# A change to a kernel

A Trainium2 kernel in raw Bass. Each change is traced through the code before it is run; then its result is given, and at the end why.

## The inputs

The reference program's inputs, by name, type and shape:

~~~text
L0_attn_x: float32 [16, 512, 256]
L0_attn_Wr: float32 [256, 256]
L0_attn_Wk: float32 [256, 256]
L0_attn_Wv: float32 [256, 256]
L0_attn_Wo: float32 [256, 256]
L0_attn_W1: float32 [1024, 256]
L0_attn_b1: float32 [1024]
L0_attn_W2: float32 [256, 1024]
L0_attn_b2: float32 [256]
L0_attn_ln1_g: float32 [256]
L0_attn_ln1_b: float32 [256]
L0_attn_ln2_g: float32 [256]
L0_attn_ln2_b: float32 [256]
L0_ffn_We: float32 [8, 256, 256]
L0_ffn_be: float32 [8, 256]
L0_ffn_Wg: float32 [256, 8]
L0_ffn_bg: float32 [8]
~~~

## The kernel

This version passes the check below. Parts that the changes do not touch are left out, as marked.

~~~python
from contextlib import ExitStack
import concourse.bass as bass
from concourse import mybir
F32 = mybir.dt.float32
F32R = mybir.dt.float32r
U32 = mybir.dt.uint32
ALU = mybir.AluOpType
ACT = mybir.ActivationFunctionType
P = 128
B, T, D, F, E = 16, 512, 256, 1024, 8
STEPS = 16
N = STEPS * B
CHUNKS = T // STEPS
TILES = N // P
DK = D // P
FK = F // P
RKV_TILES = 3 * DK
EPS = 1e-5
THRESHOLD = 2.0
DECAY = 0.9
COL_H1 = RKV_TILES * B
COL_H2 = COL_H1 + FK * B
COLS = COL_H2 + DK * B
LAG_X = -2
LAG_RKV = -1
LAG_Y = 1
LAG_S = 3
LAG_Z = 5
LAG_M = 6
LAG_F = 7
LIF_BEATS = CHUNKS + 4
FIRST_STEADY = LAG_F
LAST_FULL = CHUNKS - 1 + LAG_Y
LAST_BEAT = CHUNKS - 1 + LAG_F
C_B1, C_B2, C_G1, C_BE1 = 0, FK, FK + DK, FK + 2 * DK
C_BG = C_BE1 + DK
C_IOTA = C_BG + TILES * E
C_ID = C_IOTA + E
C_G2 = C_ID + P
C_BE2 = C_G2 + D
C_BEXP = C_BE2 + TILES * D
C_ALL = C_BEXP + D
PIECE = DK * D
PIECE0 = DK * (D + E)
W1_PIECES = DK * F // PIECE
W2_PIECES = FK * D // PIECE
PIECES = W1_PIECES + W2_PIECES + E
RAW_SLOTS = 4
TERM_SLOTS = E - 2
ROW_HH, ROW_LH, ROW_HL = 0, 32, 64
STACK = ROW_HL + E
STEADY = dict(y=(0, 1, 2, 3, 4), z_sum=5, spikes_h1=7, fin_sum=5,
              gate=(6, 7, 8, 9, 12, 13, 14, 14, 15, 16, 18, 20), add_e0=(18, 22),
              ln1_sum=7, ln1_stats=(8, 9), ln1_aggr=10, ln1_norm=13, x1_low=19,
              ln2_stats=(11, 12), ln2_aggr=13, ln2_scale=(16, 17), ln2_add=19,
              ln3_stats=20, ln3_aggr=21, ln3_shift=24, x3_low=30,
              fin_add=24, fin_stats=25, fin_aggr=26, fin_shift=28)
FILL = dict(z_sum=-1, y=(-1,) * 5, spikes_h1=-1, fin_sum=-1,
            gate=(4, 5, 6, 7, 9, 10, 10, 11, 12, 13, 17, 18), add_e0=(14, 15),
            ln1_sum=2, ln1_stats=(3, 4), ln1_aggr=5, ln1_norm=9, x1_low=15,
            ln2_stats=(0, 1), ln2_aggr=2, ln2_scale=(6, 7), ln2_add=8,
            ln3_stats=9, ln3_aggr=10, ln3_shift=16, x3_low=31,
            fin_add=24, fin_stats=25, fin_aggr=26, fin_shift=31)
DRAIN = dict(z_sum=-1, y=(-1,) * 5, spikes_h1=-1, fin_sum=-1,
             gate=(-1, 0, 1, 2, 3, 4, 5, 6, 6, 7, 12, 13), add_e0=(11, 12),
             ln1_sum=-1, ln1_stats=(-1, -1), ln1_aggr=-1, ln1_norm=4, x1_low=-1,
             ln2_stats=(0, 1), ln2_aggr=2, ln2_scale=(2, 5), ln2_add=8,
             ln3_stats=9, ln3_aggr=10, ln3_shift=14, x3_low=26,
             fin_add=15, fin_stats=16, fin_aggr=17, fin_shift=22)
class Beat:
    def __init__(self, k):
        self.k = k
    @property
    def edge(self):
        return self.k < FIRST_STEADY or self.k > LAST_FULL
    @property
    def halves(self):
        return self.k < LAG_Z
    @property
    def dve_spikes(self):
        return FK if self.edge else 0
    def value(self, per, lag, add=0):
        return per * (self.k - lag) + add
    def has(self, lag):
        return 0 <= self.k - lag < CHUNKS + (lag == LAG_X)
    def lif(self):
        return 0 <= self.k < LIF_BEATS
    def chunk(self, lag):
        return self.value(1, lag)
    def slot(self, lag, slots):
        return (self.k - lag) % slots
    def fills(self, add=0):
        done = lambda lag: min(max(self.k - lag, 0), CHUNKS)
        return 3 * done(LAG_RKV) + 4 * done(LAG_Y) + done(LAG_S) + add
    def w2_fills(self):
        return self.fills(-4 if Beat(self.k - 1).has(LAG_Y) else 0)
    def loads(self, lag, slots):
        return 16 * ((self.k - lag) // slots + 1)
def some(n):
    return n > 0
def build(nc, x_T, x_tok, w_rkv, w_o, w_1, w_2, w_e0, w_e, consts, out):
    with ExitStack() as ctx:
        def sb(name, shape, dt=F32):
            return ctx.enter_context(nc.sbuf_tensor(name, shape, dt))
        def sem(name):
            return ctx.enter_context(nc.semaphore(name))
# ... lines 107 to 111 left out
        we0_hi, we0_lo = sb("we0_hi", [P, PIECE0], F32R), sb("we0_lo", [P, PIECE0], F32R)
        we_hi, we_lo = sb("we_hi", [P, E - 1, PIECE], F32R), sb("we_lo", [P, E - 1, PIECE], F32R)
        cst = sb("cst", [P, C_ALL])
        ident = cst[:, C_ID:C_ID + P]
# ... lines 116 to 120 left out
        U = sb("U", [P, 2, STEPS, COLS])
        V = sb("V", [P, COLS])
# ... lines 123 to 136 left out
        x3_hi, x3_lo = sb("x3_hi", [P, 2, DK, N], F32R), sb("x3_lo", [P, 2, DK, N], F32R)
        term = sb("term", [P, TERM_SLOTS, PIECE0])
        odd_sum = sb("odd_sum", [P, 2, TILES, D])
        acc = sb("acc", [P, 2, TILES, D])
        res = sb("res", [P, TILES, D])
# ... lines 142 to 147 left out
        gate_b = sb("gate_b", [P, TILES, E])
        gate = sb("gate", [P, 2, TILES, E])
        gate_parts = sb("gate_parts", [P, TILES, STACK], F32R)
        gate_T = sb("gate_T", [STACK, TILES, P], F32R)
# ... lines 152 to 156 left out
        ps_proj = ctx.enter_context(nc.psum_tensor("ps_proj", [P, 2, 2, N], F32))
        ps_attn = ctx.enter_context(nc.psum_tensor("ps_attn", [P, 2, 256], F32))
        ps_zx = ctx.enter_context(nc.psum_tensor("ps_zx", [P, 2, 256], F32))
        ps_e0 = ctx.enter_context(nc.psum_tensor("ps_e0", [P, TILES, 512], F32))
        ps_e = ctx.enter_context(nc.psum_tensor("ps_e", [P, 2, TILES, D], F32))
# ... lines 162 to 173 left out
        proj_filled, proj_read = sem("proj_filled"), sem("proj_read")
# ... lines 175 to 177 left out
        x1_hi_ready, x1_lo_ready = sem("x1_hi_ready"), sem("x1_lo_ready")
        s1_ready = sem("s1_ready")
        z_ready, zT_done, xb_ready = sem("z_ready"), sem("zT_done"), sem("xb_ready")
        ln2_steps, ln3_steps = sem("ln2_steps"), sem("ln3_steps")
        x3T_done, x3_hi_ready, x3_lo_ready = sem("x3T_done"), sem("x3_hi_ready"), sem("x3_lo_ready")
        rstd_ready = [sem(f"rstd_ready{i}") for i in range(4)]
        e0_done, expert_done = sem("e0_done"), sem("expert_done")
        gate_steps, gexp_ready = sem("gate_steps"), sem("gexp_ready")
        gateT_done, gateT_ready, bias_done = sem("gateT_done"), sem("gateT_ready"), sem("bias_done")
        e0_added, term_ready = sem("e0_added"), sem("term_ready")
        even_added, odd_added = sem("even_added"), sem("odd_added")
        fin_steps, x3_ready, res_ready = sem("fin_steps"), sem("x3_ready"), sem("res_ready")
        Y_STEPS, LN1_STEPS, LN2_STEPS, LN3_STEPS, GATE_STEPS, FIN_STEPS = 6, 7, 8, 5, 17, 7
        ADDED = 16 * (E // 2 - 1)
        GATES_DONE = 15
        def pieces_of(p):
            if p < W1_PIECES:
                s = slice(p * PIECE, (p + 1) * PIECE)
                return w_1[:, s], w1_hi[:, s], w1_lo[:, s], PIECE
            p -= W1_PIECES
            if p < W2_PIECES:
                s = slice(p * PIECE, (p + 1) * PIECE)
                return w_2[:, s], w2_hi[:, s], w2_lo[:, s], PIECE
            p -= W2_PIECES
            if p == 0:
                return w_e0, we0_hi[:, :], we0_lo[:, :], PIECE0
            return w_e[p - 1], we_hi[:, p - 1, :], we_lo[:, p - 1, :], PIECE
        def pieces_in(k):
            per = {-1: range(0, 4), 0: range(4, 8), 1: range(8, 11), 2: range(11, 14), 3: range(14, 16)}
            return per.get(k, range(0))
        def run_beats(beat):
            for k in range(LAG_X, LAST_BEAT + 1):
                beat(Beat(k))
        block = ctx.enter_context(nc.Block())
        @block.sync
        def _(sp):
            def load_xt(b):
                if some(b.value(1, LAG_X + 1)):
                    sp.wait_ge(x_lo_ready, b.value(1, LAG_X + 1))
                s = b.slot(LAG_X, 2)
                sp.dma_start(xt[:, s], x_T[b.chunk(LAG_X)]).then_inc(xt_loaded[s], 16)
            def beat(b):
# ... lines 220 to 226 left out
                for p in pieces_in(b.k):
                    src, _, _, n = pieces_of(p)
                    if some(p - RAW_SLOTS + 1):
                        sp.wait_ge(split_lo, p - RAW_SLOTS + 1)
                    sp.dma_start(term[:, p % RAW_SLOTS, 0:n], src).then_inc(raw_loaded[p % RAW_SLOTS], 16)
                if b.has(LAG_Y - 1):
                    if some(b.value(LN1_STEPS, LAG_Y, 1)):
# ... lines 234 to 242 left out
        def _(pe):
            def split_product(dst, parts):
                mm, n = None, 3 * len(parts)
                i = 0
                for a_hi, a_lo, b_hi, b_lo in parts:
                    for lhs, rhs in ((a_hi, b_hi), (a_lo, b_hi), (a_hi, b_lo)):
                        mm = pe.matmul(dst, lhs, rhs, start=(i == 0), stop=(i == n - 1))
                        i += 1
                return mm
            def proj_bank(b, fill):
                if some(b.fills(fill - 1)):
                    pe.wait_ge(proj_read, b.fills(fill - 1))
                return b.fills(fill) % 2
            def rkv(b, f):
                if f == 0:
                    pe.wait_ge(x_lo_ready, b.value(1, LAG_RKV, 1))
                if b.k == LAG_RKV:
                    pe.wait_ge(wrkv_lo_ready, f + 1)
                bank = proj_bank(b, f)
                for e in range(2):
                    def cols(k):
                        c = k * D + e * P
                        return slice(c, c + P)
                    mm = split_product(ps_proj[:, bank, e, :],
                                       [(wrkv_hi[:, f, cols(k)], wrkv_lo[:, f, cols(k)], x_hi[:, k, :], x_lo[:, k, :])
                                        for k in range(DK)])
                mm.then_inc(proj_filled, 1)
            def attn(b):
                pe.wait_ge(y_steps, b.value(Y_STEPS, LAG_Y, Y_STEPS))
                if some(b.value(DK, LAG_Y)):
                    pe.wait_ge(x1_ready, b.value(DK, LAG_Y))
                if some(b.value(1, LAG_M)):
                    pe.wait_ge(gateT_ready, b.value(1, LAG_M))
                for j in range(TILES):
                    for k in range(DK):
                        mm = pe.matmul(ps_attn[:, j, :], y[:, k * N + j * P:k * N + (j + 1) * P],
                                       wo[:, k, :], start=(k == 0), stop=(k == DK - 1))
                mm.then_inc(attn_done, 1)
            def transpose4(dst, src_tile, done):
                for i in range(2):
                    for j in range(2):
                        mm = pe.transpose(dst[:, i, j * P:(j + 1) * P], src_tile(i, j), ident)
                mm.then_inc(done, 1)
            def w2(b, fill):
                bank = proj_bank(b, fill)
                pe.wait_ge(s1_ready, b.value(FK, LAG_S, FK))
                for e in range(DK):
                    for ft in range(FK):
                        for part, wp in enumerate((w2_hi, w2_lo)):
                            c = ft * D + e * P
                            mm = pe.matmul(ps_proj[:, bank, e, :], wp[:, c:c + P], s1[:, ft, :],
                                           start=(ft == 0 and part == 0), stop=(ft == FK - 1 and part == 1))
                mm.then_inc(proj_filled, 1)
            def w1(b, fill0):
                for f in range(4):
                    bank = proj_bank(b, fill0 + f)
                    def cols(k, e):
                        c = k * F + (2 * f + e) * P
                        return slice(c, c + P)
                    for e in range(2):
                        for k in range(DK):
                            if f == 0 and e == 0:
                                pe.wait_ge(x1_hi_ready, b.value(DK, LAG_Y, k + 1))
                            for wp in (w1_hi, w1_lo):
                                pe.matmul(ps_proj[:, bank, e, :], wp[:, cols(k, e)], x1_hi[:, k, :],
                                          start=(k == 0 and wp is w1_hi), stop=False)
                        for k in range(DK):
                            if f == 0 and e == 0:
                                pe.wait_ge(x1_lo_ready, b.value(DK, LAG_Y, k + 1))
                            mm = pe.matmul(ps_proj[:, bank, e, :], w1_hi[:, cols(k, e)], x1_lo[:, k, :],
                                           start=False, stop=(k == DK - 1))
                    mm.then_inc(proj_filled, 1)
            def x3_tile(b, lag, k, j):
                s = b.slot(lag, 2)
                return x3_hi[:, s, k, j * P:(j + 1) * P], x3_lo[:, s, k, j * P:(j + 1) * P]
            def expert0(b):
                pe.wait_ge(x3_lo_ready, b.value(1, LAG_M, 1))
                if some(b.value(2, LAG_M)):
                    pe.wait_ge(e0_added, b.value(2, LAG_M))
                for j in range(TILES):
                    mm = split_product(ps_e0[:, j, 0:D + E],
                                       [(*x3_tile(b, LAG_M, k, j), we0_hi[:, k * (D + E):(k + 1) * (D + E)],
                                         we0_lo[:, k * (D + E):(k + 1) * (D + E)]) for k in range(DK)])
                mm.then_inc(e0_done, 1)
            def expert(b, e):
                if some(b.value(E - 1, LAG_M, e - 2)):
                    pe.wait_ge(term_ready, b.value(E - 1, LAG_M, e - 2))
                bank = (b.slot(LAG_M, 2) * (E - 1) + e - 1) % 2
                for j in range(TILES):
                    mm = split_product(ps_e[:, bank, j, :],
                                       [(*x3_tile(b, LAG_M, k, j), we_hi[:, e - 1, k * D:(k + 1) * D],
                                         we_lo[:, e - 1, k * D:(k + 1) * D]) for k in range(DK)])
                mm.then_inc(expert_done, 1)
            def gates_T(b):
                pe.wait_ge(gate_steps, b.value(GATE_STEPS, LAG_M, GATE_STEPS))
                for j in range(TILES):
                    mm = pe.transpose(ps_attn[0:STACK, j, 0:P], gate_parts[:, j, :].bitcast(F32), ident)
                mm.then_inc(gateT_done, 1)
            def biases(b):
                pe.wait_ge(gateT_ready, b.value(1, LAG_M, 1))
                if b.has(LAG_Z):
                    pe.wait_ge(x3_lo_ready, b.value(1, LAG_Z, 1))
                if b.k == LAG_M:
                    pe.wait_ge(bias_lo_ready, 1)
                for j in range(TILES):
                    mm = pe.matmul(ps_zx[:, j, :], gate_T[:, j, :], bias_stack[:], start=True, stop=True)
                mm.then_inc(bias_done, 1)
            def z_T(b):
                pe.wait_ge(z_ready, b.value(2, LAG_Z, 2))
                if b.has(LAG_F):
                    pe.wait_ge(fin_steps, b.value(FIN_STEPS, LAG_F, 1))
                transpose4(ps_zx, lambda j, k: z[:, k, j * P:(j + 1) * P], zT_done)
            def beat(b):
# ... lines 356 to 372 left out
                if b.has(LAG_M) and b.k == LAG_M:
                    pe.wait_ge(split_lo, PIECES)
                    expert0(b)
                fill = 0
                if b.has(LAG_RKV):
                    for f in range(3):
                        if f == 2 or edge:
                            rkv(b, f)
                    fill += 3
                if b.has(LAG_S):
                    if b.k == LAG_S:
                        pe.wait_ge(split_lo, W1_PIECES + W2_PIECES)
                    w2(b, fill)
                    fill += 1
                if b.has(LAG_Y):
                    pe.wait_ge(ln1_steps, b.value(LN1_STEPS, LAG_Y, LN1_STEPS))
                    transpose4(ps_attn, lambda k, j: x1n[:, j, k * P:(k + 1) * P], x1T_done)
                if b.has(LAG_M):
                    for e in (1, 2, 3):
                        expert(b, e)
                if b.has(LAG_Y):
                    if b.k == LAG_Y:
                        pe.wait_ge(split_lo, W1_PIECES)
                    w1(b, fill)
                if b.has(LAG_M):
                    expert(b, 4)
                if b.has(LAG_Z):
                    pe.wait_ge(x3_ready, b.value(1, LAG_Z, 1))
                    transpose4(ps_zx, lambda k, j: x3[:, j, k * P:(k + 1) * P], x3T_done)
                if b.has(LAG_M):
                    gates_T(b)
                    for e in (5, 6, 7):
                        expert(b, e)
                    biases(b)
            run_beats(beat)
        @block.scalar
        def _(act):
            def copy(out_, in_):
                return nc.scalar.activation(out_, in_, ACT.Identity)
            def to_lif(b, fill, col, tiles, bias):
                bank = b.fills(fill) % 2
                dst = U[:, (b.k + 1) % 2, :, :]
                act.wait_ge(proj_filled, b.fills(fill + 1))
                if bias is None:
                    v = dst[:, :, col:col + tiles * B].rearrange("p t (g b) -> p g t b", b=B)
                    copy(v, ps_proj[:, bank, 0:tiles, :].rearrange("p g (t b) -> p g t b", b=B)).then_inc(proj_read, 1)
                    return
                for e in range(tiles):
                    last = nc.scalar.activation(dst[:, :, col + e * B:col + (e + 1) * B],
                                                ps_proj[:, bank, e, :].rearrange("p (t b) -> p t b", b=B),
                                                ACT.Identity, bias=cst[:, bias + e:bias + e + 1])
                last.then_inc(proj_read, 1)
            def read_x1(b):
                slot = b.slot(LAG_Y, 4)
                act.wait_ge(x1T_done, b.value(1, LAG_Y, 1))
                if some(b.value(2, LAG_Y + 4, 2)):
                    act.wait_ge(z_ready, b.value(2, LAG_Y + 4, 2))
                if some(b.fills()):
                    act.wait_ge(proj_filled, b.fills())
                for k in range(DK):
                    if k == 1 and b.has(LAG_M):
                        read_expert(b, 1)
                    for dst, done in ((x1_hi[:], x1_hi_ready), (x1[:, slot], x1_ready)):
                        nc.scalar.activation(dst[:, k, :], ps_attn[:, k, :], ACT.Identity,
                                             bias=cst[:, C_BE1 + k:C_BE1 + k + 1],
                                             scale=cst[:, C_G1 + k:C_G1 + k + 1]).then_inc(done, 1)
            def read_expert(b, e):
                act.wait_ge(expert_done, b.value(E - 1, LAG_M, e))
                if e == 1:
                    dst = odd_sum[:, b.slot(LAG_M, 2)].rearrange("p j d -> p (j d)")
                    if some(b.value(FIN_STEPS, LAG_M + 1)):
                        act.wait_ge(fin_steps, b.value(FIN_STEPS, LAG_M + 1))
                else:
                    dst = term[:, e - 2, 0:PIECE]
                    if some(b.value(ADDED, LAG_M + 1, 16 * (e // 2))):
                        act.wait_ge(odd_added if e % 2 else even_added, b.value(ADDED, LAG_M + 1, 16 * (e // 2)))
                if e == 1:
                    act.wait_ge(gate_steps, b.value(GATE_STEPS, LAG_M, GATES_DONE))
                bank = (b.slot(LAG_M, 2) * (E - 1) + e - 1) % 2
                for j in range(TILES):
                    last = nc.scalar.activation(dst[:, j * D:(j + 1) * D], ps_e[:, bank, j, :],
                                                ACT.Identity, scale=gate[:, b.slot(LAG_M, 2), j, e:e + 1])
                last.then_inc(term_ready, 1)
            def split_x(b):
                act.wait_ge(xt_loaded[b.slot(LAG_X, 2)], b.loads(LAG_X, 2))
                if b.has(LAG_RKV):
                    act.wait_ge(proj_filled, b.fills(3))
                copy(x_hi[:], xt[:, b.slot(LAG_X, 2)]).then_inc(x_hi_ready, 1)
            def normalised(ln, dst, src):
                for j in range(TILES):
                    last = nc.scalar.activation(dst[:, j, :], src[:, j, :], ACT.Identity,
                                                bias=shift[ln][:, j:j + 1], scale=rstd[ln][:, j:j + 1])
                return last
            def norm_x3(b):
                act.wait_ge(ln3_steps, b.value(LN3_STEPS, LAG_Z, LN3_STEPS))
                if b.has(LAG_M):
                    act.wait_ge(e0_added, b.value(2, LAG_M, 2))
                if some(b.value(1, LAG_Z)):
                    act.wait_ge(x3T_done, b.value(1, LAG_Z))
                normalised(2, x3, w).then_inc(x3_ready, 1)
            def beat(b):
                if b.k == LAG_M:
                    act.wait_ge(split_lo, PIECES)
                fill = 0
                if b.has(LAG_RKV):
                    if b.has(LAG_Y):
                        act.wait_ge(y_steps, b.value(Y_STEPS, LAG_Y, Y_STEPS))
                    for f in range(3):
                        to_lif(b, f, 2 * f * B, 2, None)
                    fill += 3
                if b.has(LAG_M):
                    act.wait_ge(gate_steps, b.value(GATE_STEPS, LAG_M, 7))
                    nc.scalar.activation(gexp[:], gdiff[:], ACT.Exp).then_inc(gexp_ready, 1)
                if b.has(LAG_S):
                    if b.has(LAG_Z):
                        act.wait_ge(z_ready, b.value(2, LAG_Z, 2))
                    to_lif(b, fill, COL_H2, 2, C_B2)
                    fill += 1
                if b.has(LAG_Y):
                    read_x1(b)
                elif b.has(LAG_M):
                    read_expert(b, 1)
                if b.has(LAG_M):
                    read_expert(b, 2)
                if b.has(LAG_Y):
                    if b.has(LAG_S):
                        act.wait_ge(s1_ready, b.value(FK, LAG_S, FK))
                    for f in (0, 1):
                        to_lif(b, fill + f, COL_H1 + 2 * f * B, 2, C_B1 + 2 * f)
                if b.has(LAG_M):
                    read_expert(b, 3)
                if b.has(LAG_Y):
                    to_lif(b, fill + 2, COL_H1 + 4 * B, 2, C_B1 + 4)
                if b.has(LAG_Z):
                    norm_x3(b)
                if b.has(LAG_Y):
                    to_lif(b, fill + 3, COL_H1 + 6 * B, 2, C_B1 + 6)
                if b.has(LAG_M):
                    read_expert(b, 4)
                if b.k == LAG_RKV:
                    act.wait_ge(consts_loaded, 16)
                    copy(bias_stack[:], bias_raw).then_inc(bias_hi_ready, 1)
                    act.wait_ge(vec_set, 5)
                if b.has(LAG_Z):
                    act.wait_ge(x3T_done, b.value(1, LAG_Z, 1))
                    if some(b.value(E - 1, LAG_Z + 2, E - 1)):
                        act.wait_ge(expert_done, b.value(E - 1, LAG_Z + 2, E - 1))
                    copy(x3_hi[:, b.slot(LAG_Z, 2)], ps_zx[:]).then_inc(x3_hi_ready, 1)
                if b.has(LAG_M):
                    act.wait_ge(gateT_done, b.value(1, LAG_M, 1))
                    if some(b.value(1, LAG_M)):
                        act.wait_ge(bias_done, b.value(1, LAG_M))
                    copy(gate_T[:], ps_attn[0:STACK, :, 0:P]).then_inc(gateT_ready, 1)
                if b.has(LAG_X):
                    split_x(b)
                if b.k == LAG_X:
                    for f in range(3):
                        act.wait_ge(wrkv_loaded[f], 16)
                        copy(wrkv_hi[:, f, :], wrkv_raw[:, f, :]).then_inc(wrkv_hi_ready, 1)
                if b.has(LAG_M):
                    for e in (5, 6, 7):
                        read_expert(b, e)
                if b.has(LAG_F):
                    act.wait_ge(fin_steps, b.value(FIN_STEPS, LAG_F, FIN_STEPS))
                    normalised(3, res, res).then_inc(res_ready, 1)
                    act.wait_ge(res_ready, b.value(1, LAG_F, 1))
                    act.dma_start(out[b.chunk(LAG_F)], res[:]).then_inc(out_stored, 16)
                for p in pieces_in(b.k):
                    _, hi, _, n = pieces_of(p)
                    act.wait_ge(raw_loaded[p % RAW_SLOTS], 16 * (p // RAW_SLOTS + 1))
                    copy(hi, term[:, p % RAW_SLOTS, 0:n]).then_inc(split_hi, 1)
            run_beats(beat)
            act.wait_ge(out_stored, 16 * CHUNKS)
        @block.vector
        def _(dve):
            v = nc.vector
            def spikes_view(slot, tile, tiles):
                return U[:, slot, :, tile * B:(tile + tiles) * B]
            def lif_part(b, c0, c1, first_half):
                s = b.k % 2
                done = lif_half if first_half else lif
                before = 2 * STEPS * b.k if first_half else b.value(2 * STEPS, 0)
                def membrane(t):
                    if some(before + 2 * t):
                        dve.wait_ge(done, before + 2 * t)
                    v.scalar_tensor_tensor(out=U[:, s, t, c0:c1], in0=V[:, c0:c1], scalar=0.5,
                                           in1=U[:, s, t, c0:c1], op0=ALU.mult, op1=ALU.add).then_inc(done, 1)
                def reset(t):
                    dve.wait_ge(done, before + 2 * t + 1)
                    u = U[:, s, t, c0:c1]
                    v.scalar_tensor_tensor(out=V[:, c0:c1], in0=u, scalar=THRESHOLD, in1=u,
                                           op0=ALU.is_lt, op1=ALU.mult).then_inc(done, 1)
                return membrane, reset
            def after(sem_, per, lag, b, n):
                dve.wait_ge(sem_, b.value(per, lag, n))
            def z_sum(b, k):
                if k == 0:
                    if some(b.value(1, LAG_Z)):
                        dve.wait_ge(zT_done, b.value(1, LAG_Z))
                    dve.wait_ge(x1_ready, b.value(DK, LAG_Z, DK))
                s2 = U[:, (b.k - 1) % 2, :, COL_H2 + k * B:COL_H2 + (k + 1) * B]
                v.scalar_tensor_tensor(out=z[:, k, :].rearrange("p (t b) -> p t b", b=B), in0=s2,
                                       scalar=THRESHOLD,
                                       in1=x1[:, b.slot(LAG_Z, 4), k, :].rearrange("p (t b) -> p t b", b=B),
                                       op0=ALU.is_ge, op1=ALU.add).then_inc(z_ready, 1)
            def y_stage(b, step):
# ... lines 579 to 600 left out
                if step == 4:
                    chain(4)
                    for k in range(DK):
                        v.scalar_tensor_tensor(out=y[:, k * N:(k + 1) * N].rearrange("p (t b) -> p t b", b=B),
                                               in0=spikes_view(slot, k, 1), scalar=THRESHOLD,
                                               in1=h[:, k * B:(k + 1) * B, :].rearrange("p c t -> p t c"),
                                               op0=ALU.is_ge, op1=ALU.mult).then_inc(y_steps, 1)
            def bn_stats(ln, j, src, steps):
                v.bn_stats(stats[ln][:, j, :], src).then_inc(steps, 1)
            def bn_aggr(b, ln, steps, per, lag, done):
                after(steps, per, lag, b, done)
                for j in range(TILES):
                    v.bn_aggr(mv[ln][:, j, :], stats[ln][:, j, :]).then_inc(steps, 1)
            def normalise(b, ln, dst, src, steps, lag):
                dve.wait_ge(rstd_ready[ln], b.value(2, lag, 2))
                for j in range(TILES):
                    v.tensor_scalar(dst[:, j, :], src[:, j, :], mv[ln][:, j, 0:1], rstd[ln][:, j:j + 1],
                                    ALU.subtract, ALU.mult).then_inc(steps, 1)
            def mean_shift(b, ln, steps, lag):
                dve.wait_ge(rstd_ready[ln], b.value(2, lag, 2))
                v.scalar_tensor_tensor(out=shift[ln][:], in0=mv[ln][:, :, 0], scalar=-1.0, in1=rstd[ln][:],
                                       op0=ALU.mult, op1=ALU.mult).then_inc(steps, 1)
            def ln1_sum(b):
                dve.wait_ge(attn_done, b.value(1, LAG_Y, 1))
                dve.wait_ge(xa_loaded, b.value(16, LAG_Y, 16))
                if some(b.value(1, LAG_Y)):
                    dve.wait_ge(x1T_done, b.value(1, LAG_Y))
                v.tensor_tensor(x1n[:], xa[:], ps_attn[:], ALU.add).then_inc(ln1_steps, 1)
            def ln2_scale(b, j):
                if j == 0 and some(b.value(1, LAG_Z)):
                    dve.wait_ge(x3_ready, b.value(1, LAG_Z))
                v.scalar_tensor_tensor(out=w[:, j, :], in0=ps_zx[:, j, :], scalar=mv[1][:, j, 0:1],
                                       in1=ln2_gain, op0=ALU.subtract, op1=ALU.mult).then_inc(ln2_steps, 1)
            def ln2_add(b, j):
                v.scalar_tensor_tensor(out=w[:, j, :], in0=w[:, j, :], scalar=rstd[1][:, j:j + 1],
                                       in1=xb[:, j, :], op0=ALU.mult, op1=ALU.add).then_inc(ln2_steps, 1)
            def x1_low(b):
                dve.wait_ge(x1_ready, b.value(DK, LAG_Y, DK))
                dve.wait_ge(x1_hi_ready, b.value(DK, LAG_Y, DK))
                if some(b.fills()):
                    dve.wait_ge(proj_filled, b.fills())
                v.tensor_tensor(x1_lo[:], x1[:, b.slot(LAG_Y, 4)], x1_hi[:].bitcast(F32),
                                ALU.subtract).then_inc(x1_lo_ready, DK)
            def x3_low(b):
                dve.wait_ge(x3_hi_ready, b.value(1, LAG_Z, 1))
                s = b.slot(LAG_Z, 2)
                if some(b.value(E - 1, LAG_Z + 2, E - 1)):
                    dve.wait_ge(expert_done, b.value(E - 1, LAG_Z + 2, E - 1))
                v.tensor_tensor(x3_lo[:, s], ps_zx[:], x3_hi[:, s].bitcast(F32),
                                ALU.subtract).then_inc(x3_lo_ready, 1)
            def gate_stage(b, step):
# ... lines 652 to 681 left out
                if step in (7, 8):
                    chain(10)
                    if step == 7:
                        if some(b.value(E - 1, LAG_M + 2, E - 1)):
                            dve.wait_ge(term_ready, b.value(E - 1, LAG_M + 2, E - 1))
                        if some(b.value(1, LAG_M + 2, 1)):
                            dve.wait_ge(gateT_done, b.value(1, LAG_M + 2, 1))
                    dst, at, weight = ((gate[:, gslot], 0, g1st), (gate_b[:], 1, g2nd))[step - 7]
                    for j in range(TILES):
                        v.tensor_scalar(dst[:, j, :], cst[:, C_IOTA:C_IOTA + E], top_atf[:, j, at:at + 1],
                                        weight[:, j:j + 1], ALU.is_equal, ALU.mult).then_inc(gate_steps, 1)
                if step == 9:
                    chain(14)
                    v.tensor_tensor(gate[:, gslot], gate[:, gslot], gate_b[:], ALU.add).then_inc(gate_steps, 1)
                if step == 10:
                    chain(GATES_DONE)
                    if some(b.value(1, LAG_M)):
                        dve.wait_ge(gateT_done, b.value(1, LAG_M))
                    for row in (ROW_HH, ROW_HL):
                        last = v.tensor_copy(gate_parts[:, :, row:row + E], gate[:, gslot])
                    last.then_inc(gate_steps, 1)
                if step == 11:
                    chain(GATES_DONE + 1)
                    v.tensor_tensor(gate_parts[:, :, ROW_LH:ROW_LH + E], gate[:, gslot],
                                    gate_parts[:, :, 0:E].bitcast(F32), ALU.subtract).then_inc(gate_steps, 1)
            def add_e0(b, j):
                if j == 0:
                    dve.wait_ge(gate_steps, b.value(GATE_STEPS, LAG_M, GATES_DONE))
                    if some(b.value(FIN_STEPS, LAG_M + 1)):
                        dve.wait_ge(fin_steps, b.value(FIN_STEPS, LAG_M + 1))
                v.scalar_tensor_tensor(out=acc[:, b.slot(LAG_M, 2), j, :], in0=ps_e0[:, j, 0:D],
                                       scalar=gate[:, b.slot(LAG_M, 2), j, 0:1], in1=x3[:, j, :],
                                       op0=ALU.mult, op1=ALU.add).then_inc(e0_added, 1)
            def fin_stage(b, step):
                chain = lambda n: after(fin_steps, FIN_STEPS, LAG_F, b, n)
                if step == 0:
                    dve.wait_ge(bias_done, b.value(1, LAG_F, 1))
                    dve.wait_ge(term_ready, b.value(E - 1, LAG_F, E - 1))
                    last_term = term[:, E - 3, 0:PIECE].rearrange("p (j d) -> p j d", j=TILES)
                    v.tensor_tensor(last_term, last_term, ps_zx[:], ALU.add).then_inc(fin_steps, 1)
                if step == 1:
                    dve.wait_ge(even_added, b.value(ADDED, LAG_F, ADDED))
                    dve.wait_ge(odd_added, b.value(ADDED, LAG_F, ADDED))
                    if some(b.value(16, LAG_F)):
                        dve.wait_ge(out_stored, b.value(16, LAG_F))
                    v.tensor_tensor(res[:], acc[:, b.slot(LAG_F, 2)], odd_sum[:, b.slot(LAG_F, 2)],
                                    ALU.add).then_inc(fin_steps, 1)
                if step == 2:
                    chain(2)
                    for j in range(TILES):
                        bn_stats(3, j, res[:, j, :], fin_steps)
                if step == 3:
                    bn_aggr(b, 3, fin_steps, FIN_STEPS, LAG_F, 4)
                if step == 4:
                    mean_shift(b, 3, fin_steps, LAG_F)
            def split_weights(b, slot):
                if slot >= 0 and slot % 8 == 5 and slot // 8 < len(pieces_in(b.k - 1)):
                    p = pieces_in(b.k - 1)[slot // 8]
                    _, hi, lo, n = pieces_of(p)
                    dve.wait_ge(split_hi, p + 1)
                    v.tensor_tensor(lo, term[:, p % RAW_SLOTS, 0:n], hi.bitcast(F32),
                                    ALU.subtract).then_inc(split_lo, 1)
            def side(b, slot):
                split_weights(b, slot)
                at = STEADY if not b.edge else FILL if b.k < FIRST_STEADY else DRAIN
                if b.has(LAG_Z):
                    if slot == at["z_sum"]:
# ... lines 749 to 778 left out
                if b.has(LAG_M):
                    for step in range(12):
                        if slot == at["gate"][step]:
                            gate_stage(b, step)
                if b.has(LAG_Y) and slot == at["x1_low"]:
# ... lines 784 to 819 left out
            def lif_columns(b):
                has = [0 <= b.k - lag < CHUNKS for lag in (0, 2, 4)]
                edges = [0, COL_H1, COL_H2, COLS]
                return edges[has.index(True)], edges[3 - has[::-1].index(True)]
            def spikes_h1(b):
                if some(b.w2_fills()):
                    dve.wait_ge(proj_filled, b.w2_fills())
                for ft in range(FK - b.dve_spikes, FK):
                    v.tensor_scalar(s1[:, ft, :].rearrange("p (t b) -> p t b", b=B),
                                    U[:, (b.k - 1) % 2, :, COL_H1 + ft * B:COL_H1 + (ft + 1) * B],
                                    THRESHOLD, None, ALU.is_ge).then_inc(s1_ready, 1)
            def beat(b):
# ... lines 832 to 834 left out
                if b.lif():
                    c0, c1 = lif_columns(b)
                    if some(b.fills()):
                        dve.wait_ge(proj_read, b.fills())
                    mid = (c0 + c1) // 2 if b.halves else c0
                    membrane, reset = lif_part(b, mid, c1, False)
                    if b.halves:
                        membrane_half, reset_half = lif_part(b, c0, mid, True)
                    for t in range(STEPS):
# ... lines 844 to 850 left out
                        side(b, 2 * t + 1)
                else:
                    for slot in range(2 * STEPS):
                        side(b, slot)
# ... lines 855 to 865 left out
            dve.wait_ge(bias_hi_ready, 1)
            rows = slice(ROW_HL, STACK)
            v.tensor_tensor(bias_stack[rows, :], bias_raw[rows, :], bias_stack[rows, :].bitcast(F32),
                            ALU.subtract).then_inc(bias_lo_ready, 1)
            run_beats(beat)
        @block.gpsimd
        def _(pool):
            g = nc.gpsimd
            def reciprocal_std(b, ln, steps, per, lag, done):
                pool.wait_ge(steps, b.value(per, lag, done))
                g.tensor_scalar(veps[ln][:], mv[ln][:, :, 1], EPS, None, ALU.add).then_inc(rstd_ready[ln], 1)
                pool.wait_ge(rstd_ready[ln], b.value(2, lag, 1))
                g.tensor_tensor(rstd[ln][:], veps[ln][:], neg_half[:], ALU.pow).then_inc(rstd_ready[ln], 1)
            def spikes_h1(b, part):
                if part == 0:
                    if some(b.value(2 * STEPS, 0)):
                        pool.wait_ge(lif, b.value(2 * STEPS, 0))
                    if some(b.w2_fills()):
                        pool.wait_ge(proj_filled, b.w2_fills())
                for e in range(2):
                    ft = 2 * part + e
                    last = g.tensor_scalar(s1[:, ft, :].rearrange("p (t b) -> p t b", b=B),
                                           U[:, (b.k - 1) % 2, :, COL_H1 + ft * B:COL_H1 + (ft + 1) * B],
                                           THRESHOLD, None, ALU.is_ge)
                last.then_inc(s1_ready, 2)
            def split_x(b):
                pool.wait_ge(x_hi_ready, b.value(1, LAG_X, 1))
                g.tensor_tensor(x_lo[:], xt[:, b.slot(LAG_X, 2)], x_hi[:].bitcast(F32),
                                ALU.subtract).then_inc(x_lo_ready, 1)
            def add_even(b, lag, e):
                pool.wait_ge(term_ready, b.value(E - 1, lag, e))
                if e == 2:
                    pool.wait_ge(e0_added, b.value(2, lag, 2))
                if some(b.value(ADDED, lag, 16 * (e // 2 - 1))):
                    pool.wait_ge(even_added, b.value(ADDED, lag, 16 * (e // 2 - 1)))
                g.dma_start(acc[:, b.slot(lag, 2)].rearrange("p j d -> p (j d)"), term[:, e - 2, 0:PIECE],
                            accum_op=ALU.add).then_inc(even_added, 16)
            def add_odd(b, lag, e):
                pool.wait_ge(term_ready, b.value(E - 1, lag, e))
                if some(b.value(ADDED, lag, 16 * (e // 2 - 1))):
                    pool.wait_ge(odd_added, b.value(ADDED, lag, 16 * (e // 2 - 1)))
                if e == E - 1:
                    pool.wait_ge(fin_steps, b.value(FIN_STEPS, lag, 1))
                g.dma_start(odd_sum[:, b.slot(lag, 2)].rearrange("p j d -> p (j d)"), term[:, e - 2, 0:PIECE],
                            accum_op=ALU.add).then_inc(odd_added, 16)
            def add_bias(b):
                pool.wait_ge(xb_loaded, b.value(16, LAG_Z, 16))
                g.dma_start(xb[:], x_tok[b.chunk(LAG_Z)], accum_op=ALU.add).then_inc(xb_ready, 16)
            def beat(b):
                has_y, has_z, has_m, has_f = (b.has(lag) for lag in (LAG_Y, LAG_Z, LAG_M, LAG_F))
                if b.has(LAG_S):
                    for part in range((FK - b.dve_spikes) // 2):
                        spikes_h1(b, part)
                if has_f:
                    add_even(b, LAG_F, 4)
# ... lines 921 to 935 left out
                if has_f:
                    reciprocal_std(b, 3, fin_steps, FIN_STEPS, LAG_F, 6)
                if has_m:
                    add_odd(b, LAG_M, 3)
                if b.has(LAG_X):
                    split_x(b)
            g.memset(neg_half[:], -0.5).then_inc(pool_set, 1)
            pool.wait_ge(pool_set, 1)
            run_beats(beat)
def kernel(**inputs):
# ... lines 946 to 961 left out
        wide(np.arange(E, dtype=np.float32)), np.eye(P, dtype=np.float32),
        wide(a["L0_attn_ln2_g"]), wide(a["L0_attn_ln2_b"]), wide(a["L0_attn_ln2_b"]), bias_rows], axis=1)
    arrays = {
# ... lines 965 to 971 left out
        "w_e0": k_first(np.concatenate([we[0], a["L0_ffn_Wg"]], axis=1)).reshape(P, PIECE0),
        "w_e": np.stack([k_first(we[e]).reshape(P, PIECE) for e in range(1, E)]),
        "consts": consts,
    }
    nc = bacc.Bacc("TRN2", target_bir_lowering=False, num_devices=1)
    args = []
    for name in arrays:
        arrays[name] = np.ascontiguousarray(arrays[name])
        args.append(nc.dram_tensor(name, arrays[name].shape, F32, kind="ExternalInput").ap())
    out = nc.dram_tensor("out", (CHUNKS, P, TILES, D), F32, kind="ExternalOutput").ap()
# ... lines 982 to 986 left out
~~~

## The check

Each version is built for the chip and then run in the instruction-level simulator with its race detector on. The run must end, and the outputs must be finite and agree with the reference within bounds. A version can fail by a data race, a semaphore race, a deadlock, NaN or inf, wrong values, a read of memory that it has not written, or a refusal by the build. The simulator fills memory that was never written with NaN and refuses most reads of bytes that still belong to an earlier tile.

## Change 1, to the kernel above

~~~diff
--- before.py
+++ after.py
@@ -190,6 +190,13 @@
         Y_STEPS, LN1_STEPS, LN2_STEPS, LN3_STEPS, GATE_STEPS, FIN_STEPS = 6, 7, 8, 5, 17, 7
         ADDED = 16 * (E // 2 - 1)
         GATES_DONE = 15
+        def experts_of(fill):
+            if fill == E - 2:
+                return (E - 1,), range(TILES)
+            first = 1 + 2 * (fill // TILES)
+            return (first, first + 1), (fill % TILES,)
+        def term_fills(e):
+            return min(2 * ((e + 1) // 2), E - 1)
         def pieces_of(p):
             if p < W1_PIECES:
                 s = slice(p * PIECE, (p + 1) * PIECE)
@@ -324,14 +331,16 @@
                                        [(*x3_tile(b, LAG_M, k, j), we0_hi[:, k * (D + E):(k + 1) * (D + E)],
                                          we0_lo[:, k * (D + E):(k + 1) * (D + E)]) for k in range(DK)])
                 mm.then_inc(e0_done, 1)
-            def expert(b, e):
-                if some(b.value(E - 1, LAG_M, e - 2)):
-                    pe.wait_ge(term_ready, b.value(E - 1, LAG_M, e - 2))
-                bank = (b.slot(LAG_M, 2) * (E - 1) + e - 1) % 2
-                for j in range(TILES):
-                    mm = split_product(ps_e[:, bank, j, :],
-                                       [(*x3_tile(b, LAG_M, k, j), we_hi[:, e - 1, k * D:(k + 1) * D],
-                                         we_lo[:, e - 1, k * D:(k + 1) * D]) for k in range(DK)])
+            def expert(b, fill):
+                if some(b.value(E - 1, LAG_M, fill - 1)):
+                    pe.wait_ge(term_ready, b.value(E - 1, LAG_M, fill - 1))
+                bank = (b.slot(LAG_M, 2) * (E - 1) + fill) % 2
+                experts, tiles = experts_of(fill)
+                rows = slice(experts[0] - 1, experts[-1])
+                for j in tiles:
+                    dst = ps_e[:, bank] if len(experts) == 2 else ps_e[:, bank, j:j + 1, :]
+                    mm = split_product(dst, [(*x3_tile(b, LAG_M, k, j), we_hi[:, rows, k * D:(k + 1) * D],
+                                              we_lo[:, rows, k * D:(k + 1) * D]) for k in range(DK)])
                 mm.then_inc(expert_done, 1)
             def gates_T(b):
                 pe.wait_ge(gate_steps, b.value(GATE_STEPS, LAG_M, GATE_STEPS))
@@ -388,21 +397,21 @@
                     pe.wait_ge(ln1_steps, b.value(LN1_STEPS, LAG_Y, LN1_STEPS))
                     transpose4(ps_attn, lambda k, j: x1n[:, j, k * P:(k + 1) * P], x1T_done)
                 if b.has(LAG_M):
-                    for e in (1, 2, 3):
-                        expert(b, e)
+                    for part in (0, 1, 2):
+                        expert(b, part)
                 if b.has(LAG_Y):
                     if b.k == LAG_Y:
                         pe.wait_ge(split_lo, W1_PIECES)
                     w1(b, fill)
                 if b.has(LAG_M):
-                    expert(b, 4)
+                    expert(b, 3)
                 if b.has(LAG_Z):
                     pe.wait_ge(x3_ready, b.value(1, LAG_Z, 1))
                     transpose4(ps_zx, lambda k, j: x3[:, j, k * P:(k + 1) * P], x3T_done)
                 if b.has(LAG_M):
                     gates_T(b)
-                    for e in (5, 6, 7):
-                        expert(b, e)
+                    for part in (4, 5, 6):
+                        expert(b, part)
                     biases(b)
             run_beats(beat)
         @block.scalar
@@ -431,27 +440,29 @@
                     act.wait_ge(proj_filled, b.fills())
                 for k in range(DK):
                     if k == 1 and b.has(LAG_M):
-                        read_expert(b, 1)
+                        read_expert(b, 0)
                     for dst, done in ((x1_hi[:], x1_hi_ready), (x1[:, slot], x1_ready)):
                         nc.scalar.activation(dst[:, k, :], ps_attn[:, k, :], ACT.Identity,
                                              bias=cst[:, C_BE1 + k:C_BE1 + k + 1],
                                              scale=cst[:, C_G1 + k:C_G1 + k + 1]).then_inc(done, 1)
-            def read_expert(b, e):
-                act.wait_ge(expert_done, b.value(E - 1, LAG_M, e))
-                if e == 1:
-                    dst = odd_sum[:, b.slot(LAG_M, 2)].rearrange("p j d -> p (j d)")
-                    if some(b.value(FIN_STEPS, LAG_M + 1)):
-                        act.wait_ge(fin_steps, b.value(FIN_STEPS, LAG_M + 1))
-                else:
-                    dst = term[:, e - 2, 0:PIECE]
-                    if some(b.value(ADDED, LAG_M + 1, 16 * (e // 2))):
+            def read_expert(b, fill):
+                act.wait_ge(expert_done, b.value(E - 1, LAG_M, fill + 1))
+                experts, tiles = experts_of(fill)
+                bank = (b.slot(LAG_M, 2) * (E - 1) + fill) % 2
+                for e in experts:
+                    if e == 1:
+                        if some(b.value(FIN_STEPS, LAG_M + 1)):
+                            act.wait_ge(fin_steps, b.value(FIN_STEPS, LAG_M + 1))
+                    elif some(b.value(ADDED, LAG_M + 1, 16 * (e // 2))):
                         act.wait_ge(odd_added if e % 2 else even_added, b.value(ADDED, LAG_M + 1, 16 * (e // 2)))
-                if e == 1:
+                if fill == 0:
                     act.wait_ge(gate_steps, b.value(GATE_STEPS, LAG_M, GATES_DONE))
-                bank = (b.slot(LAG_M, 2) * (E - 1) + e - 1) % 2
-                for j in range(TILES):
-                    last = nc.scalar.activation(dst[:, j * D:(j + 1) * D], ps_e[:, bank, j, :],
-                                                ACT.Identity, scale=gate[:, b.slot(LAG_M, 2), j, e:e + 1])
+                for e in experts:
+                    for j in tiles:
+                        dst = odd_sum[:, b.slot(LAG_M, 2), j, :] if e == 1 else term[:, e - 2, j * D:(j + 1) * D]
+                        src = ps_e[:, bank, e - experts[0] if len(experts) == 2 else j, :]
+                        last = nc.scalar.activation(dst, src, ACT.Identity,
+                                                    scale=gate[:, b.slot(LAG_M, 2), j, e:e + 1])
                 last.then_inc(term_ready, 1)
             def split_x(b):
                 act.wait_ge(xt_loaded[b.slot(LAG_X, 2)], b.loads(LAG_X, 2))
@@ -491,16 +502,16 @@
                 if b.has(LAG_Y):
                     read_x1(b)
                 elif b.has(LAG_M):
+                    read_expert(b, 0)
+                if b.has(LAG_M):
                     read_expert(b, 1)
-                if b.has(LAG_M):
-                    read_expert(b, 2)
                 if b.has(LAG_Y):
                     if b.has(LAG_S):
                         act.wait_ge(s1_ready, b.value(FK, LAG_S, FK))
                     for f in (0, 1):
                         to_lif(b, fill + f, COL_H1 + 2 * f * B, 2, C_B1 + 2 * f)
                 if b.has(LAG_M):
-                    read_expert(b, 3)
+                    read_expert(b, 2)
                 if b.has(LAG_Y):
                     to_lif(b, fill + 2, COL_H1 + 4 * B, 2, C_B1 + 4)
                 if b.has(LAG_Z):
@@ -508,7 +519,7 @@
                 if b.has(LAG_Y):
                     to_lif(b, fill + 3, COL_H1 + 6 * B, 2, C_B1 + 6)
                 if b.has(LAG_M):
-                    read_expert(b, 4)
+                    read_expert(b, 3)
                 if b.k == LAG_RKV:
                     act.wait_ge(consts_loaded, 16)
                     copy(bias_stack[:], bias_raw).then_inc(bias_hi_ready, 1)
@@ -530,8 +541,8 @@
                         act.wait_ge(wrkv_loaded[f], 16)
                         copy(wrkv_hi[:, f, :], wrkv_raw[:, f, :]).then_inc(wrkv_hi_ready, 1)
                 if b.has(LAG_M):
-                    for e in (5, 6, 7):
-                        read_expert(b, e)
+                    for part in (4, 5, 6):
+                        read_expert(b, part)
                 if b.has(LAG_F):
                     act.wait_ge(fin_steps, b.value(FIN_STEPS, LAG_F, FIN_STEPS))
                     normalised(3, res, res).then_inc(res_ready, 1)
@@ -893,7 +904,7 @@
                 g.tensor_tensor(x_lo[:], xt[:, b.slot(LAG_X, 2)], x_hi[:].bitcast(F32),
                                 ALU.subtract).then_inc(x_lo_ready, 1)
             def add_even(b, lag, e):
-                pool.wait_ge(term_ready, b.value(E - 1, lag, e))
+                pool.wait_ge(term_ready, b.value(E - 1, lag, term_fills(e)))
                 if e == 2:
                     pool.wait_ge(e0_added, b.value(2, lag, 2))
                 if some(b.value(ADDED, lag, 16 * (e // 2 - 1))):
@@ -901,7 +912,7 @@
                 g.dma_start(acc[:, b.slot(lag, 2)].rearrange("p j d -> p (j d)"), term[:, e - 2, 0:PIECE],
                             accum_op=ALU.add).then_inc(even_added, 16)
             def add_odd(b, lag, e):
-                pool.wait_ge(term_ready, b.value(E - 1, lag, e))
+                pool.wait_ge(term_ready, b.value(E - 1, lag, term_fills(e)))
                 if some(b.value(ADDED, lag, 16 * (e // 2 - 1))):
                     pool.wait_ge(odd_added, b.value(ADDED, lag, 16 * (e // 2 - 1)))
                 if e == E - 1:
~~~

### Trace

1. Hunks in order.
 - Helpers: `experts_of(fill)` and `term_fills(e)`.
 - PE `expert(b, fill)`: wait on `term_ready`, bank of `ps_e`, a 3-D `dst`, and a 3-D `we_hi`/`we_lo` slice.
 - PE beat: fills 0,1,2, then 3, then 4,5,6.
 - ACT `read_x1`: `read_expert(b, 0)`.
 - ACT `read_expert`: waits on `expert_done`, `fin_steps`, `even_added`, `odd_added` and `gate_steps`; writes `odd_sum` or `term`.
 - ACT beat: the same seven places, numbered 0..6.
 - Pool `add_even`, `add_odd`: the `term_ready` threshold uses `term_fills(e)`.

2. Tables. `experts_of`: 0 gives (1,2),(0,); 1 gives (1,2),(1,); 2 gives (3,4),(0,); 3 gives (3,4),(1,); 4 gives (5,6),(0,); 5 gives (5,6),(1,); 6 gives (7,),(0,1). All 14 expert/tile pairs occur once. `term_fills`: e=2 gives 2, e=3 gives 4, e=4 gives 4, e=5 gives 6, e=6 gives 6, and e=7 gives min(8,7)=7. Each value is the count of fills after which both tiles of e are stored.

3. Shapes and legality. `rows = slice(experts[0] - 1, experts[-1])` is 0:2, 2:4, 4:6 or 6:7. The moving operand `we_hi[:, rows, k*D:(k+1)*D]` is [128,2,256], with steps 512 and 1; `dst = ps_e[:, bank]` is [128,2,256]. That is 512 columns, 2048 bytes. Does the wider matmul cross a bank? PSUM holds `ps_proj` 4096, `ps_attn` 2048, `ps_zx` 2048, `ps_e0` 4096 and `ps_e` 4096 bytes, 16384 in all. Each is a multiple of 2048, so `ps_e[:, bank]` is exactly one bank. The Trainium skill's page "TensorE: Matmul & The Clock Gate" gives 128×512 as the moving limit for all dtypes, so 512 is at the limit and legal. In fill 6 both sides are [128,1,256]. Partitions come from dim 0 only in every operand.

4. Accumulation bits. In fills 0..5 one group of six matmuls covers the bank, with `start` on the first. In fill 6, tile 0's group finishes before tile 1's `start` clears the bank's bits; the data stay, as "PSUM — Partial Sum Buffer" states that only bits are cleared. No two groups are open together in one bank.

5. Placement of values. Fill 0 leaves expert 1 in `ps_e[:, bank, 0]` and expert 2 in index 1, both for token tile 0. The reader takes `e - experts[0] if len(experts) == 2 else j`: index 0 for e=1, index 1 for e=2, and index j for fill 6. The destination is `odd_sum[..., j, :]` for e=1 or `term[:, e - 2, j*D:(j+1)*D]`, scaled by `gate[..., j, e:e+1]`. These agree with the product.

6. Bank reuse. PE waits for `term_ready >= 7n + fill - 1`. Chunk 0 runs banks 0,1,0,1,0,1,0; chunk 1 (slot 1) runs 1,0,1,0,1,0,1. Chunk 1 fill 0 uses bank 1, last used by chunk 0 fill 5, whose read is increment 6; the wait is 7-1=6. Chunk 2 fill 0 uses bank 0, last used by chunk 1 fill 5, increment 13; the wait is 14-1=13. Fill 2 waits for 7n+1, the read of fill 0. No read meets a write in one bank.

7. Overwriting `term`. Fill 0 at beat k now writes `term[:, 0]` for e=2 after `even_added >= 48(k-7)+16`, the previous chunk's first even add. Fill 1 repeats that wait. Fill 2 writes slots 1 and 2 after odd 48(k-7)+16 and even 48(k-7)+32. Fill 4 writes slots 3 and 4 after odd +32 and even +48. Fill 6 writes slot 5 after odd +48; that add itself waits for `fin_steps`, so DVE's update of `last_term` is finished too. At k=6 the values are at most 0 and `some` drops the waits; raw pieces in `term` are done by `act.wait_ge(split_lo, PIECES)`.

8. Can the raised semaphore values be met by other increments? Every even add first waits for `even_added >= 48n + 16*(e//2 - 1)`, so one add is in flight per semaphore, and the same holds for odd. That matters because a DMA's semaphore climbs engine by engine. The waits for 16, 32 and 48 then each have a single meaning.

9. Reads of `term` and `odd_sum` by DMA. `add_even(2)` waits 7n+2: fills 0 and 1 are stored, and the number is unchanged. `add_odd(3)` waits 7n+4: slot 1 is full, and `odd_sum` was full at 2. `add_even(4)` waits 7n+4, odd 5 waits 7n+6, even 6 waits 7n+6 and odd 7 waits 7n+7. DVE's fin step 0 waits for 7n+7. `odd_sum` is overwritten at fills 0 and 1 only after `fin_steps >= 7(k-7)`, the end of chunk k-8, which held the same slot. No premature read appears.

10. Deadlock, fill 0. It now needs the even add 2 of chunk k-7. Is that add issued in the previous beat? Pool's beat opens its adds with `add_even(b, LAG_F, 4)`, which itself waits for `even_added >= 48(k-7)+16`. Only Pool produces that, so add 2 must be issued earlier, in beat k-1. It needs `term_ready` 7(k-7)+2 and `e0_added` 2(k-7)+2, both from beat k-1. Nothing of ACT's current beat is needed.

11. Deadlock, fill 2. It now needs even add 4 of chunk k-7, Pool's first add in this beat, behind `spikes_h1`. That waits for `lif` and `proj_filled` at `w2_fills()`, from the previous beat or earlier. Its `term_ready` 7(k-7)+4 dates from beat k-1. The wait can be met.

12. Deadlock, fill 4. It now needs even add 6 besides odd 5. Part of Pool's beat is left out, so the exact position is unseen. The printed `reciprocal_std(b, 3, ..., 6)` waits for `fin_steps` 6 of LAG_F, and fin step 1 waits for `even_added` and `odd_added` at full `ADDED`; so adds 5, 6 and 7 precede that line in Pool's order. Formerly ACT read 5 then read 6 back to back, so only a Pool wait depending on read 5 of this beat could close a loop. The printed users of those late counts are PE fill 6 and later, DVE's `LAG_M + 2` wait, and the fin step and adds of the next beat. None stands in front of add 6.

13. `add_odd(b, LAG_M, 3)` now waits for 7n+4 instead of 7n+3, holding Pool until ACT's fill 3. Between fills 2 and 3 ACT waits for `proj_filled`, `ln3_steps`, `e0_added` and `x3T_done`. Behind the blocked line Pool has only `split_x`, whose `x_lo_ready` feeds the next beat's `rkv`, and the next beat. Could `ln3_steps` need Pool's later work? It needs `rstd_ready` for the normalisation; if that reciprocal stood in the next beat, the old wait would not help either, since DVE needs it in this beat. PE fill 3 needs `term_ready` 7n+2 and sits after `w1`, whose banks ACT releases before fill 3, except that `to_lif(fill+2)` and `to_lif(fill+3)` precede `read_expert(b, 3)` on ACT and PE issues all of `w1` first. The orders match.

14. Gates and x3. `gate_steps >= 17n+15` is awaited at fill 0, ahead of columns 1 and 2, and later fills follow on ACT. DVE rewrites the gate slot after seven reads of chunk n-2. `x3_hi`/`x3_lo` reuse waits for seven `expert_done`, still seven per chunk. In drain beats `elif b.has(LAG_M)` runs fill 0 once, and fill 1 follows.

15. Weighing: counts, banks, slots and thresholds all agree. The riskiest new access is fill 2's store into `term[:, 2]` before its former place, closed by `even_added >= 48(k-7)+32` with the add at the head of Pool's beat. The remaining doubt is Pool's unprinted order and the 3-D matmul operands. The forecast is a pass.

Verdict before the run: it passes the check (chance of passing: 90 in 100).

### Result

The version passed the check. It also gave the right result on a Trainium2 chip.

## Why change 1 passed

A near version failed with a data race:

~~~text
PsumBankConflict: PSUM bank conflict (core 0): Activation READ(ps_proj) and the earlier PE WRITE(ps_proj) both use PSUM bank 0, partitions 0-31, and nothing orders them: the earlier instruction is PE instruction #777 and engine Activation is only synchronized with PE instructions through #758.
Prior Instruction I-1200 :  PE Matmult out=[dt.float32@ps_proj_set+256:[[1024, 128], [1, 256]]] in=[dt.float32r@x1_hi_set:[[512, 128], [1, 256]], dt.float32r@w1_hi_set+640:[[2048, 128], [1, 128]]] start_tensor_calc=True stop_tensor_calc=False tile_size=(128, 128) tile_position=(0, 0) 
[cut]
~~~

From that version to this one:

~~~diff
--- before.py
+++ after.py
@@ -398,6 +398,6 @@
                     transpose4(ps_attn, lambda k, j: x1n[:, j, k * P:(k + 1) * P], x1T_done)
                 if b.has(LAG_M):
-                    for fill in (0, 1, 2):
-                        expert(b, fill)
+                    for part in (0, 1, 2):
+                        expert(b, part)
                 if b.has(LAG_Y):
                     if b.k == LAG_Y:
@@ -411,6 +411,6 @@
                 if b.has(LAG_M):
                     gates_T(b)
-                    for fill in (4, 5, 6):
-                        expert(b, fill)
+                    for part in (4, 5, 6):
+                        expert(b, part)
                     biases(b)
             run_beats(beat)
@@ -542,6 +542,6 @@
                         copy(wrkv_hi[:, f, :], wrkv_raw[:, f, :]).then_inc(wrkv_hi_ready, 1)
                 if b.has(LAG_M):
-                    for fill in (4, 5, 6):
-                        read_expert(b, fill)
+                    for part in (4, 5, 6):
+                        read_expert(b, part)
                 if b.has(LAG_F):
                     act.wait_ge(fin_steps, b.value(FIN_STEPS, LAG_F, FIN_STEPS))
~~~

The place most easily broken is the PE beat's local `fill`, a `ps_proj` counter, which must survive the expert loop until `w1(b, fill)`. The near version wrote `for fill in (0, 1, 2)`; Python leaves the name at 2. This version's `for part in (0, 1, 2)` keeps it at 4 (three from `rkv`, one from `w2`).

At k = 6, `b.fills()` is 21 + 20 + 3 = 44. For f = 2, `proj_bank` should wait for `proj_read` 49; the near version waits for 47. Both 50 and 48 are even, so the bank is still 0 and only the wait is weakened: PE can write bank 0 before Activation has read the f = 0 result. The message's PE write is `w1_hi_set+640`, which is column (2·2 + 1)·128, so f = 2, e = 1, with `x1_hi` k = 0, into `ps_proj_set+256`. The Activation read is likely `to_lif` of f = 0; the beat is not named.

The deciding rule, that `w1` must receive the running fill count, comes from the code. The bank rule is in the message and on the Trainium skill's PSUM page. The expert change itself holds because `experts_of`, `term_fills` and the reader's index agree.

The trace in hindsight. The forecast was right. Steps 2 and 5 to 9 decided it, by matching fills, banks and thresholds. A gap remains: step 13 says "PE issues all of w1 first" but never checks what `w1(b, fill)` receives after the new loop, the one place the near version broke. Steps 10 to 13 rested partly on Pool's left-out order; the result settles that doubt, and the doubt about 3-D matmul operands, which also gave the right result on the chip.

To carry over. When a change renumbers a loop inside a long Python function, check that the loop variable does not reuse a counter that a later call still takes. A clobbered counter can keep the bank's parity and weaken only the semaphore wait.
